# Embedding lookups with pairwise field dot products and a three-layer MLP

A Trainium2 kernel in raw Bass, and a series of changes to it. Each change is traced through the code, then its result is given.

Each fetch brings 128 embedding rows into SBUF: most by indirect gathers that gpsimd issues into the `rows` ring, three by single-row DMAs on the sync and scalar queues. The tensor engine transposes two fetches per loop `pair` into one bank of `xt_ps`, the vector engine copies them to `xt`, and `gram_pair` multiplies each sample's 32 field vectors with each other into `gram_ps`. Hot fields of the middle blocks skip the gather: one-hot masks select their rows by matmul into `hot_ps`, the scalar engine copies them to `hot_xt`, and `place` puts them into `xt`. Vector and scalar engines copy the dot products into `z`, and MLP stages for the first three blocks run at fixed pairs, while the last block runs as four sets of 32 samples. Counting semaphores order all engines, together with each queue's own order.

## The inputs

The reference program's inputs, by name, type and shape:

~~~text
dense_ctx: float32 [512, 16]
ids: int32 [512, 32]
tbl_0: float32 [12500, 256]
tbl_1: float32 [1000, 256]
tbl_2: float32 [1000, 256]
tbl_3: float32 [1250, 256]
tbl_4: float32 [12500, 256]
tbl_5: float32 [12500, 256]
tbl_6: float32 [12500, 256]
tbl_7: float32 [1000, 256]
tbl_8: float32 [12500, 256]
tbl_9: float32 [1000, 256]
tbl_10: float32 [1250, 256]
tbl_11: float32 [1250, 256]
tbl_12: float32 [1000, 256]
tbl_13: float32 [1250, 256]
tbl_14: float32 [1000, 256]
tbl_15: float32 [1000, 256]
tbl_16: float32 [12500, 256]
tbl_17: float32 [1250, 256]
tbl_18: float32 [12500, 256]
tbl_19: float32 [1250, 256]
tbl_20: float32 [12500, 256]
tbl_21: float32 [1250, 256]
tbl_22: float32 [1250, 256]
tbl_23: float32 [1000, 256]
tbl_24: float32 [1000, 256]
tbl_25: float32 [1250, 256]
tbl_26: float32 [1250, 256]
tbl_27: float32 [1250, 256]
tbl_28: float32 [1250, 256]
tbl_29: float32 [1250, 256]
tbl_30: float32 [1000, 256]
tbl_31: float32 [1000, 256]
W_top1: float32 [512, 512]
b_top1: float32 [512]
W_top2: float32 [512, 256]
b_top2: float32 [256]
W_top3: float32 [256, 1]
~~~

## The kernel

This version passes the check below.

~~~python
from contextlib import ExitStack
import concourse.bass as bass
from concourse import mybir
F32 = mybir.dt.float32
I32 = mybir.dt.int32
U8 = mybir.dt.uint8
ALU = mybir.AluOpType
ACT = mybir.ActivationFunctionType
P = 128
FIELDS = 32
QUADS = P // FIELDS
BATCH = 512
DIM = 256
CHUNKS = DIM // P
GROUPS = BATCH // QUADS
SLOTS = FIELDS // QUADS
H1 = 512
H2 = 256
N1 = H1 // P
N2 = H2 // P
DENSE = 16
ROW_BYTES = DIM * 4
BLOCK = 128
BLOCKS = BATCH // BLOCK
BLOCK_GROUPS = BLOCK // QUADS
HOTS = (0, 2, 2, 0)
HOT = max(HOTS)
HOT_CHUNKS = 8
HOT_BATCH = BATCH - BLOCK
UNIT = tuple((l, b) for b in range(BLOCKS - 1) for l in range(HOT - HOTS[b + 1], HOT))
UNITS = len(UNIT)
UNIT_STEPS = HOT_CHUNKS * CHUNKS
MASKS = 3
COLD = tuple(FIELDS - hot for hot in HOTS)
OWN = tuple(QUADS * cold for cold in COLD)
BLOCK_FETCHES = tuple(BLOCK_GROUPS - hot for hot in HOTS)
FIRST_FETCH = tuple(sum(BLOCK_FETCHES[:b]) for b in range(BLOCKS))
FETCHES = sum(BLOCK_FETCHES)
PAIRS = FETCHES // 2
RING = 10
PARTS = tuple((BLOCK_GROUPS * b + first, BLOCK_GROUPS * b + end) for b in range(BLOCKS)
              for first, end in (((0, 16), (16, 32)) if b < BLOCKS - 2 else
                                 ((0, 16), (16, 24), (24, 32)) if b < BLOCKS - 1 else
                                 ((0, 8), (8, 16), (16, 24), (24, 32))))
SET = 32
SETS = BLOCK // SET
FIRST_SET = len(PARTS) - SETS
HALF = FIELDS // 2
FOURS = HALF // QUADS
PACKED = FOURS + 1
ALONE = ((3, 15, 0), (2, 11, 60))
MOVED = ((1, 7, 20, 0), (0, 3, 24, 1))
DENSE_ALONE = 104
MOVES = len(ALONE) + len(MOVED)
SINGLE = (43, 83, 111)
SP_ROWS = 320
ACT_ROWS = P * len(SINGLE) - SP_ROWS
ACT_ROW_PAIRS = range(10, 42)
LOAD = 32
GATHERED = tuple(n for n in range(FETCHES) if n not in SINGLE)
FIRST_IDLE_PASSES = (26, 36)
WIDE = H2 // QUADS
TAIL = H2 + WIDE
FIRST_PAIR = tuple(first // 2 for first in FIRST_FETCH)
SETS_AT = {PAIRS - n: what for n, what in ((7, ("h1", 0)), (6, ("turn", 0)), (5, ("h2", 0)),
                                           (4, ("h1", 1)), (3, ("turn", 1)), (2, ("h2", 1)))}
def block_of(fetch):
    return max(b for b in range(BLOCKS) if fetch >= FIRST_FETCH[b])
def group_of(fetch):
    b = block_of(fetch)
    return BLOCK_GROUPS * b + fetch - FIRST_FETCH[b]
def groups_by(pair):
    fetch = 2 * pair + 2
    return group_of(fetch) if fetch < FETCHES else GROUPS
def last_pair(b):
    return (FIRST_FETCH[b] + BLOCK_FETCHES[b]) // 2 - 1
def placed_by(pair):
    return sum(HOTS[block_of(2 * n)] > 0 for n in range(pair + 1))
def dots_by_pair():
    at = {}
    for part, (_, end) in enumerate(PARTS[:-1]):
        ready = next(pair for pair in range(PAIRS) if groups_by(pair) >= end)
        if part >= FIRST_SET:
            first, pieces = ready + 1, ((0, 4), (4, 8))
        elif end == BLOCK_GROUPS * (BLOCKS - 1):
            first, pieces = ready + 2, ((0, 8),)
        elif end == BLOCK_GROUPS * (BLOCKS - 1) - 8:
            first, pieces = ready + 2, ((0, 4), (4, 8))
        else:
            first, pieces = ready + 2, ((0, 2), (2, 4), (4, 6), (6, 8))
        for i, piece in enumerate(pieces):
            at.setdefault(first + i, []).append((part, piece))
    return at
DOTS_AT = dots_by_pair()
MOVE_AT = {**{FIRST_PAIR[1] + 4 + n: ((0, n),) for n in range(MOVES)},
           **{FIRST_PAIR[2] + 4 + n: ((1, n),) for n in range(MOVES)},
           FIRST_PAIR[3] + 1: ((2, 0), (2, 1)), FIRST_PAIR[3] + 2: ((2, 2), (2, 3))}
def mlp_stages():
    at = {}
    for n in range(2 * N1):
        at.setdefault(26 + n, []).append(("h1", 0, n // 2, n % 2, 2))
    for m in range(N2):
        at.setdefault(35 + m, []).append(("h2", 0, m))
    at.setdefault(38, []).append(("y", 0))
    for m in range(N1):
        at.setdefault(FIRST_PAIR[2] + 9 + m, []).append(("h1", 1, m, 0, 1))
    for m in range(N2):
        at.setdefault(FIRST_PAIR[2] + 14, []).append(("h2", 1, m))
    at.setdefault(FIRST_PAIR[2] + 15, []).append(("y", 1))
    for m in range(N1):
        at.setdefault(FIRST_PAIR[3] + 4 + m, []).append(("h1", 2, m, 0, 1))
    for m in range(N2):
        at.setdefault(FIRST_PAIR[3] + 9, []).append(("h2", 2, m))
    at.setdefault(FIRST_PAIR[3] + 10, []).append(("y", 2))
    return at
MLP_AT = mlp_stages()
def lookups_by_pair():
    at = {}
    pair = 3
    for unit in range(UNITS):
        first = 0
        for steps in (3, 3, 3, 3, 4):
            at[pair] = (unit, first, first + steps)
            first += steps
            pair += 1
    return at
LOOKUP_AT = lookups_by_pair()
UNIT_END = {unit: pair for pair, (unit, _, end) in LOOKUP_AT.items() if end == UNIT_STEPS}
FIRST_USE = {l: min(n for n, (table, _) in enumerate(UNIT) if table == l) for l, _ in UNIT}
UNIT_START = {unit: pair for pair, (unit, first, _) in LOOKUP_AT.items() if first == 0}
TAIL_AT = 17
LOAD_AT = {TAIL_AT: ("tail",), 2: ("table", 1, 0), 3: ("table", 1, 1), 5: ("ids", 1),
           **{10 + n: ("w1_packed", n) for n in range(PACKED)}, 16: ("w2",),
           **{24 + n: ("w1", n) for n in range(SLOTS)}}
def tower_kernel(nc, ids, single_ids, hot_ids, hot_tables, tables, dense, w1, w1_packed, w2, vectors, tail, y):
    with ExitStack() as ctx:
        def sb(name, shape, dt=F32):
            return ctx.enter_context(nc.sbuf_tensor(name, shape, dt))
        def psum(name, shape):
            return ctx.enter_context(nc.psum_tensor(name, shape, F32))
        def sem(name):
            return ctx.enter_context(nc.semaphore(name))
        ids_sb = sb("ids_sb", [P, 2, FETCHES], I32)
        idx = sb("idx", [P, FETCHES], I32)
        ident = sb("ident", [P, P])
        rows = sb("rows", [P, RING, DIM])
        single_sb = sb("single_sb", [1, 2, SP_ROWS + ACT_ROWS], I32)
        row_at = sb("row_at", [1, SP_ROWS + ACT_ROWS], I32)
        single_rows = sb("single_rows", [P, len(SINGLE), DIM])
        hot_ids_sb = sb("hot_ids_sb", [P, BLOCKS - 1, HOT, BLOCK], I32)
        hot_number_i = sb("hot_number_i", [P, HOT_CHUNKS], I32)
        hot_number = sb("hot_number", [P, HOT_CHUNKS])
        hot_sb = sb("hot_sb", [P, HOT, HOT_CHUNKS, DIM])
        mask = sb("mask", [P, MASKS, HOT_CHUNKS, BLOCK])
        hot_xt = sb("hot_xt", [P, CHUNKS, HOT_BATCH, HOT])
        xt = sb("xt", [P, 2, CHUNKS, 2, QUADS, FIELDS])
        last_xt = sb("last_xt", [P, BLOCKS - 1, CHUNKS, HOT, QUADS, FIELDS])
        z = sb("z", [P, SLOTS, BATCH])
        z_alone = sb("z_alone", [P, BATCH - BLOCK])
        w1_sb = sb("w1_sb", [P, SLOTS, H1])
        w1_packed_sb = sb("w1_packed_sb", [P, PACKED, H1])
        w2_sb = sb("w2_sb", [P, N1, H2])
        vec_sb = sb("vec_sb", [P, N1 + 2 * N2])
        h1 = sb("h1", [P, N1, BLOCK])
        tail_sb = sb("tail_sb", [P, TAIL])
        set_sums = sb("set_sums", [P, SETS, P])
        set_h1 = sb("set_h1", [P, SETS, QUADS, SET])
        set_terms = sb("set_terms", [P, SETS, WIDE])
        set_parts = sb("set_parts", [P, SETS])
        first_row = sb("first_row", [P, SET])
        adder = sb("adder", [P, SET])
        h2 = sb("h2", [P, N2, BLOCK])
        y_row = sb("y_row", [1, BATCH])
        single_u8 = single_rows[:].bitcast(U8)
        tables_u8 = tables.rearrange("r d -> (r d)").bitcast(U8)
        b1 = vec_sb[:, 0:N1]
        b2 = vec_sb[:, N1:N1 + N2]
        w3 = vec_sb[:, N1 + N2:N1 + 2 * N2]
        b2_row = tail_sb[:, 0:H2]
        w3_wide = tail_sb[:, H2:TAIL]
        xt_ps = psum("xt_ps", [P, 2, CHUNKS, 2, P])
        gram_ps = psum("gram_ps", [P, 3, 16, FIELDS])
        hot_ps = psum("hot_ps", [P, 4, BLOCK])
        act_ps = psum("act_ps", [P, 4, BLOCK])
        dve_ps = psum("dve_ps", [P, 4, BLOCK])
        h1_ps = [act_ps[:, 0, :], dve_ps[:, 0, :], act_ps[:, 1, :], dve_ps[:, 1, :]]
        h2_ps = [act_ps[:, 2, :], dve_ps[:, 2, :]]
        y_ps = dve_ps[0:1, 3, :]
        last_ps = [xt_ps[:, PAIRS % 2, 0, 0, :], hot_ps[:, 0, :]]
        last_banks = [gram_ps[:, n].rearrange("p a b -> p (a b)")[:, 0:P]
                      for n in ((len(PARTS) - 2) % 3, (len(PARTS) - 3) % 3)]
        set_sum_ps = [hot_ps[:, 2, :]] * (SETS - 1) + [last_banks[0]]
        set_turned_ps = [hot_ps[:, 3, :]] * (SETS - 1) + [last_banks[1]]
        set_h2_ps = [act_ps[:, 3, 0:WIDE]] * (SETS - 1) + [dve_ps[:, 0, 0:WIDE]]
        set_y_ps = [xt_ps[0:1, n // (SETS - 1), 0, 0, SET * n:SET * (n + 1)] for n in range(SETS)]
        ids_loaded = sem("ids_loaded")
        single_loaded = sem("single_loaded")
        hot_ids_loaded = [sem(f"hot_ids_loaded_{n}") for n in range(BLOCKS - 1)]
        hot_loaded = [[sem(f"hot_loaded_{l}_{n}") for n in range(2)] for l in range(HOT)]
        dense_loaded = sem("dense_loaded")
        w1_loaded = sem("w1_loaded")
        w1_packed_loaded = sem("w1_packed_loaded")
        z_zeroed = sem("z_zeroed")
        dense_alone_loaded = sem("dense_alone_loaded")
        moved = [sem(f"moved_{b}") for b in range(BLOCKS - 1)]
        w2_loaded = sem("w2_loaded")
        vec_loaded = sem("vec_loaded")
        idx_ready = sem("idx_ready")
        row_summed = sem("row_summed")
        row_at_ready = sem("row_at_ready")
        ident_zeroed = sem("ident_zeroed")
        ident_ready = sem("ident_ready")
        numbered = sem("numbered")
        number_ready = sem("number_ready")
        mask_ready = sem("mask_ready")
        looked_up = sem("looked_up")
        hot_copied = sem("hot_copied")
        rows_landed = [sem(f"rows_landed_{n}") for n in range(RING)]
        single_landed = [sem(f"single_landed_{n}") for n in range(len(SINGLE))]
        transposed = sem("transposed")
        xt_ready = sem("xt_ready")
        xt_last_dve = sem("xt_last_dve")
        xt_last_act = sem("xt_last_act")
        hot_placed = sem("hot_placed")
        hot_placed_last = sem("hot_placed_last")
        gram_done = sem("gram_done")
        adder_ready = sem("adder_ready")
        tail_loaded = sem("tail_loaded")
        set_summed = sem("set_summed")
        set_copied = sem("set_copied")
        last_copied_dve = sem("last_copied_dve")
        set_turned = sem("set_turned")
        set_h1_act = sem("set_h1_act")
        last_h1_dve = sem("last_h1_dve")
        set_h2_done = sem("set_h2_done")
        set_parts_dve = sem("set_parts_dve")
        set_y_done = sem("set_y_done")
        z_dve = sem("z_dve")
        z_act = sem("z_act")
        h1_done = sem("h1_done")
        h1_act = sem("h1_act")
        h1_dve = sem("h1_dve")
        h2_done = sem("h2_done")
        h2_act = sem("h2_act")
        h2_dve = sem("h2_dve")
        y_done = sem("y_done")
        y_copied = sem("y_copied")
        y_stored = sem("y_stored")
        z_by_quad = z[:].rearrange("p s (g q) -> p q g s", q=QUADS)
        def copy_dots(copy, quads, part, piece):
            first, end = PARTS[part]
            for q, jq in [(q, jq) for q in quads for jq in range(QUADS)][piece[0]:piece[1]]:
                if first < BLOCK_GROUPS * (BLOCKS - 1):
                    last = copy(
                        z_by_quad[FIELDS * jq:FIELDS * (jq + 1), q, first:end, :].rearrange(
                            "p g (h s) -> p g h s", s=FOURS),
                        gram_ps[FIELDS * q:FIELDS * (q + 1), part % 3, 0:end - first, :].rearrange(
                            "p g (h j s) -> p j g h s", j=QUADS, s=FOURS)[:, jq])
                    continue
                lo = 1 if jq == 0 else 0
                last = copy(
                    z_by_quad[FIELDS * jq:FIELDS * (jq + 1), q, first:end, lo:SLOTS],
                    gram_ps[FIELDS * q:FIELDS * (q + 1), part % 3, 0:end - first, SLOTS * jq + lo:SLOTS * (jq + 1)])
            return last
        def copy_own(copy, pair, places):
            bank = pair % 2
            if not HOTS[block_of(2 * pair)]:
                return copy(xt[:, bank, :, places].rearrange("p k l q f -> p k (l q f)"),
                            xt_ps[:, bank, :, places].rearrange("p k l r -> p k (l r)"))
            b = block_of(2 * pair)
            return copy(xt[:, bank, :, places].rearrange("p k l q f -> p (k l) q f")[:, :, :, 0:COLD[b]],
                        xt_ps[:, bank, :, places, 0:OWN[b]].rearrange("p k l (q f) -> p (k l) q f", q=QUADS))
        def copy_shared(copy, fetch, ps, chunks, count):
            b = block_of(fetch)
            field = fetch - FIRST_FETCH[b]
            to = last_xt[:, b - 1, chunks, 0:HOTS[b]].rearrange("p k g q f -> p k (g q) f")
            return copy(to[:, :, :, field:field + count].rearrange("p k s f -> p k f s"), ps)
        def place_hot(copy, pair):
            s = QUADS * group_of(2 * pair) - BLOCK
            b = block_of(2 * pair)
            return copy(xt[:, pair % 2].rearrange("p k l q f -> p k (l q) f")[:, :, :, COLD[b]:FIELDS],
                        hot_xt[:, :, s:s + 2 * QUADS, HOT - HOTS[b]:HOT])
        def place_hot_last(copy, b):
            s = BLOCK * b - QUADS * HOTS[b]
            return copy(last_xt[:, b - 1, :, 0:HOTS[b]].rearrange("p k g q f -> p k (g q) f")[:, :, :, COLD[b]:FIELDS],
                        hot_xt[:, :, s:s + QUADS * HOTS[b], HOT - HOTS[b]:HOT])
        def fetch_rows(engine, kind, lo, hi):
            _, starts = nc.values_load_multi_w_load_instructions(
                row_at[:, lo:hi], engines=[kind], min_val=0, max_val=(tables.shape[0] - 1) * ROW_BYTES,
                skip_runtime_bounds_check_because="each DMA checks its own address against the table's end")
            for n, start in enumerate(starts):
                at, p = divmod(lo + n, P)
                yield engine.dma_start(single_u8[p:p + 1, at, :], tables_u8[bass.ds(start, ROW_BYTES)]
                                       ).then_inc(single_landed[at], 16)
        block = ctx.enter_context(nc.Block())
        @block.sync
        def _(sp):
            sp.dma_start(ids_sb[:], ids).then_inc(ids_loaded, 16)
            sp.dma_start(single_sb[:], single_ids).then_inc(single_loaded, 16)
            sp.wait_ge(row_at_ready, 1)
            for lo in range(0, SP_ROWS, LOAD):
                for _ in fetch_rows(sp, mybir.EngineType.SP, lo, min(lo + LOAD, SP_ROWS)):
                    pass
            sp.wait_ge(y_copied, BLOCKS + 1)
            sp.dma_start(y.rearrange("b o -> o b"), y_row[:]).then_inc(y_stored, 16)
            sp.wait_ge(y_stored, 16)
        @block.gpsimd
        def _(pool):
            nc.gpsimd.iota(hot_number_i[:], pattern=[[1, HOT_CHUNKS]], base=0,
                           channel_multiplier=HOT_CHUNKS).then_inc(numbered, 1)
            nc.gpsimd.memset(ident[:], 0.0).then_inc(ident_zeroed, 1)
            pool.wait_ge(ident_zeroed, 1)
            nc.gpsimd.affine_select(out=ident[:], in_=ident[:], compare_op=ALU.not_equal, fill=1.0,
                                    base=0, pattern=[[-1, P]], channel_multiplier=1).then_inc(ident_ready, 1)
            pool.wait_ge(idx_ready, 1)
            for n, fetch in enumerate(GATHERED):
                if n == RING:
                    pool.wait_ge(idx_ready, 2)
                if n >= RING:
                    pool.wait_ge(transposed, GATHERED[n - RING] + 1)
                pool.indirect_dma_start(rows[:, n % RING, :], None, tables,
                                        bass.IndirectOffsetOnAxis(idx[:, fetch:fetch + 1], 0)
                                        ).then_inc(rows_landed[n % RING], 16)
        @block.tensor
        def _(pe):
            def fetched(fetch):
                if fetch in SINGLE:
                    n = SINGLE.index(fetch)
                    pe.wait_ge(single_landed[n], 16 * P)
                    return single_rows[:, n, :]
                n = GATHERED.index(fetch)
                pe.wait_ge(rows_landed[n % RING], 16 * (n // RING + 1))
                return rows[:, n % RING, :]
            def transpose_fetch(fetch):
                x = fetched(fetch)
                for k in range(CHUNKS):
                    last = nc.tensor.transpose(xt_ps[:, fetch // 2 % 2, k, fetch % 2, :], x[:, P * k:P * (k + 1)],
                                               ident[:])
                last.then_inc(transposed, 1)
            def gram_group(g, group_xt):
                part = max(n for n in range(len(PARTS)) if g >= PARTS[n][0])
                at = g - PARTS[part][0]
                if at == 0 and part >= 3:
                    pe.wait_ge(z_dve, part - 2)
                    pe.wait_ge(z_act, part - 2)
                for k in range(CHUNKS):
                    for q in range(QUADS):
                        x = group_xt[:, k, q, :]
                        last = nc.tensor.matmul(gram_ps[FIELDS * q:FIELDS * (q + 1), part % 3, at, :],
                                                x, x, start=(k == 0), stop=(k == CHUNKS - 1))
                last.then_inc(gram_done, 1)
            def gram_fetch(fetch):
                gram_group(group_of(fetch), xt[:, fetch // 2 % 2, :, fetch % 2])
            def gram_last(b):
                pe.wait_ge(hot_placed_last, sum(hot > 0 for hot in HOTS[:b + 1]))
                for n in range(HOTS[b]):
                    gram_group(BLOCK_GROUPS * (b + 1) - HOTS[b] + n, last_xt[:, b - 1, :, n])
            def wait_placed(pair):
                if HOTS[block_of(2 * pair)]:
                    pe.wait_ge(hot_placed, placed_by(pair))
            def gram_pair(pair):
                pe.wait_ge(xt_ready, pair + 1)
                wait_placed(pair)
                for place in range(2):
                    gram_fetch(2 * pair + place)
                b = block_of(2 * pair)
                if HOTS[b] and pair == last_pair(b):
                    gram_last(b)
            def look_up(unit, first, end):
                l, b = UNIT[unit]
                for step in range(first, end):
                    k, c = divmod(step, HOT_CHUNKS)
                    if step == 0:
                        pe.wait_ge(mask_ready, unit + 1)
                        if unit:
                            pe.wait_ge(hot_copied, unit)
                    if unit == FIRST_USE[l] and k == 0 and c % (HOT_CHUNKS // 2) == 0:
                        pe.wait_ge(hot_loaded[l][2 * c // HOT_CHUNKS], 16)
                    last = nc.tensor.matmul(hot_ps[:, k, :], hot_sb[:, l, c, P * k:P * (k + 1)],
                                            mask[:, unit % MASKS, c, :],
                                            start=(c == 0), stop=(c == HOT_CHUNKS - 1))
                if end == UNIT_STEPS:
                    last.then_inc(looked_up, 1)
            def idle(passes):
                for _ in range(passes):
                    nc.tensor.transpose(hot_ps[:, 0, :], ident[:], ident[:])
            def h1_part(b, m, n, count):
                if n == 0:
                    if m == 0 and b:
                        pe.wait_ge(h2_act, b)
                    elif m == 1 and b:
                        pe.wait_ge(y_copied, b)
                    elif m >= 2:
                        pe.wait_ge(h1_dve if m % 2 else h1_act, 2 * b + 1)
                if n == 0 and m == 0:
                    parts = sum(end <= BLOCK_GROUPS * (b + 1) for _, end in PARTS)
                    pe.wait_ge(z_dve, parts)
                    pe.wait_ge(z_act, parts)
                    if b == 0:
                        pe.wait_ge(dense_alone_loaded, 16)
                        pe.wait_ge(w1_packed_loaded, 16 * PACKED)
                    pe.wait_ge(moved[b], 16 * MOVES)
                middle = PACKED - PACKED // count
                for s in range(middle * n, PACKED if n == count - 1 else middle):
                    samples = slice(BLOCK * b, BLOCK * (b + 1))
                    last = nc.tensor.matmul(h1_ps[m], w1_packed_sb[:, s, P * m:P * (m + 1)],
                                            z[:, FOURS + s, samples] if s < FOURS else z_alone[:, samples],
                                            start=(s == 0), stop=(s == PACKED - 1))
                if n == count - 1:
                    last.then_inc(h1_done, 1)
            def set_h1_sums(n):
                if n == 0:
                    pe.wait_ge(dense_loaded, 16)
                    pe.wait_ge(w1_loaded, 16 * SLOTS)
                    pe.wait_ge(hot_copied, UNITS)
                elif n < SETS - 1:
                    pe.wait_ge(set_h1_act, n)
                pe.wait_ge(z_dve, FIRST_SET + n + 1)
                pe.wait_ge(z_act, FIRST_SET + n + 1)
                first = BLOCK * (BLOCKS - 1) + SET * n
                for s in range(SLOTS):
                    for m in range(N1):
                        last = nc.tensor.matmul(set_sum_ps[n][SET * m:SET * (m + 1), :], z[:, s, first:first + SET],
                                                w1_sb[:, s, P * m:P * (m + 1)],
                                                start=(s == 0), stop=(s == SLOTS - 1))
                last.then_inc(set_summed, 1)
            def set_turn(n):
                if n == SETS - 1:
                    pe.wait_ge(last_copied_dve, 1)
                else:
                    pe.wait_ge(set_copied, n + 1)
                nc.tensor.transpose(set_turned_ps[n], set_sums[:, n, :], ident[:]).then_inc(set_turned, 1)
            def set_h2(n):
                if n == 0:
                    pe.wait_ge(tail_loaded, 16)
                    pe.wait_ge(adder_ready, 1)
                    pe.wait_ge(h2_act, BLOCKS - 1)
                elif n == SETS - 1:
                    pe.wait_ge(y_copied, BLOCKS - 1)
                else:
                    pe.wait_ge(set_parts_dve, n)
                for t in range(QUADS):
                    nc.tensor.matmul(set_h2_ps[n][SET * t:SET * (t + 1), :], first_row[:],
                                     b2_row[:, WIDE * t:WIDE * (t + 1)], start=True, stop=False)
                if n == SETS - 1:
                    pe.wait_ge(last_h1_dve, 1)
                else:
                    pe.wait_ge(set_h1_act, n + 1)
                for k in range(N1):
                    for t in range(QUADS):
                        last = nc.tensor.matmul(set_h2_ps[n][SET * t:SET * (t + 1), :], set_h1[:, n, k, :],
                                                w2_sb[:, k, WIDE * t:WIDE * (t + 1)],
                                                start=False, stop=(k == N1 - 1))
                last.then_inc(set_h2_done, 1)
            def set_y(n):
                pe.wait_ge(set_parts_dve, n + 1)
                nc.tensor.matmul(set_y_ps[n], set_parts[:, n:n + 1], adder[:]).then_inc(set_y_done, 1)
            def set_at(pair):
                if pair in SETS_AT:
                    kind, n = SETS_AT[pair]
                    if kind == "h1":
                        set_h1_sums(n)
                    elif kind == "turn":
                        set_turn(n)
                    else:
                        set_h2(n)
            def h2_part(b, m):
                if b == 0:
                    pe.wait_ge(w2_loaded, 16)
                pe.wait_ge(h1_act, 2 * b + 2)
                for k in (0, 2, 1, 3):
                    if m == 0 and k % 2:
                        pe.wait_ge(h1_dve, 2 * b + k // 2 + 1)
                    last = nc.tensor.matmul(h2_ps[m], w2_sb[:, k, P * m:P * (m + 1)],
                                            h1[:, k, :], start=(k == 0), stop=(k == N1 - 1))
                last.then_inc(h2_done, 1)
            def y_all(b):
                if b == 0:
                    pe.wait_ge(vec_loaded, 16)
                pe.wait_ge(h2_dve, b + 1)
                for m in reversed(range(N2)):
                    if m == 0:
                        pe.wait_ge(h2_act, b + 1)
                    last = nc.tensor.matmul(y_ps, w3[:, m:m + 1], h2[:, m, :],
                                            start=(m == N2 - 1), stop=(m == 0))
                last.then_inc(y_done, 1)
            def mlp_at(pair):
                for kind, *what in MLP_AT.get(pair, ()):
                    if kind == "h1":
                        h1_part(*what)
                    elif kind == "h2":
                        h2_part(*what)
                    else:
                        y_all(*what)
            pe.wait_ge(ident_ready, 1)
            idle(FIRST_IDLE_PASSES[0])
            for place in range(2):
                transpose_fetch(place)
            idle(FIRST_IDLE_PASSES[1])
            for pair in range(1, PAIRS - 1):
                for place in range(2):
                    transpose_fetch(2 * pair + place)
                gram_pair(pair - 1)
                if pair in LOOKUP_AT:
                    look_up(*LOOKUP_AT[pair])
                mlp_at(pair)
                set_at(pair)
            gram_pair(PAIRS - 2)
            transpose_fetch(FETCHES - 2)
            x = fetched(FETCHES - 1)
            pe.wait_ge(set_h1_act, 2)
            for k in range(CHUNKS):
                last = nc.tensor.transpose(last_ps[k], x[:, P * k:P * (k + 1)], ident[:])
            last.then_inc(transposed, 1)
            pe.wait_ge(xt_ready, PAIRS)
            wait_placed(PAIRS - 1)
            gram_fetch(FETCHES - 2)
            pe.wait_ge(xt_last_dve, 1)
            pe.wait_ge(xt_last_act, 1)
            gram_fetch(FETCHES - 1)
            set_h1_sums(SETS - 2)
            set_h1_sums(SETS - 1)
            set_turn(SETS - 2)
            set_turn(SETS - 1)
            set_y(0)
            set_y(1)
            set_h2(SETS - 2)
            set_h2(SETS - 1)
            set_y(SETS - 2)
            set_y(SETS - 1)
        def last_own(copy, k):
            return copy(xt[:, (PAIRS - 1) % 2, k, 1, :, 0:COLD[-1]],
                        last_ps[k][:, 0:OWN[-1]].rearrange("p (q f) -> p q f", q=QUADS))
        @block.vector
        def _(dve):
            dve.wait_ge(ids_loaded, 16)
            for lo, hi in ((0, RING + 1), (RING + 1, FETCHES)):
                nc.vector.tensor_tensor(idx[:, lo:hi], ids_sb[:, 0, lo:hi], ids_sb[:, 1, lo:hi],
                                        ALU.add).then_inc(idx_ready, 1)
            dve.wait_ge(single_loaded, 16)
            nc.vector.tensor_tensor(row_at[:], single_sb[:, 0, :], single_sb[:, 1, :],
                                    ALU.add).then_inc(row_summed, 1)
            dve.wait_ge(row_summed, 1)
            nc.vector.tensor_scalar(row_at[:], row_at[:], ROW_BYTES, None, ALU.mult).then_inc(row_at_ready, 1)
            nc.vector.memset(z_alone[:], 0.0).then_inc(z_zeroed, 1)
            nc.vector.memset(z[0:FIELDS, 0, BATCH - BLOCK:BATCH], 1.0).then_inc(z_zeroed, 1)
            dve.wait_ge(numbered, 1)
            nc.vector.tensor_copy(hot_number[:], hot_number_i[:]).then_inc(number_ready, 1)
            def make_mask(unit):
                l, b = UNIT[unit]
                if unit == 0:
                    dve.wait_ge(number_ready, 1)
                if unit == 0 or b != UNIT[unit - 1][1]:
                    dve.wait_ge(hot_ids_loaded[b], 16)
                if unit >= MASKS:
                    dve.wait_ge(looked_up, unit - MASKS + 1)
                for c in range(HOT_CHUNKS):
                    last = nc.vector.tensor_scalar(mask[:, unit % MASKS, c, :],
                                                   hot_ids_sb[:, b, l, :],
                                                   hot_number[:, c:c + 1], None, ALU.is_equal)
                last.then_inc(mask_ready, 1)
            def copy_pair(pair):
                dve.wait_ge(transposed, 2 * pair + 2)
                if HOTS[block_of(2 * pair)]:
                    copy_shared(nc.vector.tensor_copy, 2 * pair, xt_ps[:, pair % 2, :, :, OWN[block_of(2 * pair)]:P],
                                slice(0, CHUNKS), 2)
                copy_own(nc.vector.tensor_copy, pair, slice(0, 2)).then_inc(xt_ready, 1)
            def dots(part, piece):
                dve.wait_ge(gram_done, PARTS[part][1])
                last = copy_dots(nc.vector.tensor_copy, (0, 1), part, piece)
                if piece[1] == 8:
                    last.then_inc(z_dve, 1)
            def h1_relu(b, m):
                dve.wait_ge(h1_done, N1 * b + m + 1)
                nc.vector.tensor_scalar(h1[:, m, :], h1_ps[m], b1[:, m:m + 1], 0.0,
                                        ALU.add, ALU.max).then_inc(h1_dve, 1)
            def h2_relu(b):
                dve.wait_ge(h2_done, N2 * b + 2)
                nc.vector.tensor_scalar(h2[:, 1, :], h2_ps[1], b2[:, 1:2], 0.0,
                                        ALU.add, ALU.max).then_inc(h2_dve, 1)
            def y_copy(b):
                dve.wait_ge(y_done, b + 1)
                nc.vector.tensor_copy(y_row[:, BLOCK * b:BLOCK * (b + 1)], y_ps).then_inc(y_copied, 1)
            def set_sum_terms(n):
                if n == 0:
                    dve.wait_ge(tail_loaded, 16)
                dve.wait_ge(set_h2_done, n + 1)
                nc.vector.scalar_tensor_tensor(set_terms[:, n, :], set_h2_ps[n], 0.0, w3_wide, ALU.max, ALU.mult,
                                               accum_out=set_parts[:, n:n + 1]).then_inc(set_parts_dve, 1)
            def mlp_behind(pair):
                if SETS_AT.get(pair - 1, ("", 0))[0] == "h2":
                    set_sum_terms(SETS_AT[pair - 1][1])
                for kind, b, *what in MLP_AT.get(pair - 1, ()):
                    if kind == "h1" and what[0] % 2 and what[1] == what[2] - 1:
                        h1_relu(b, what[0])
                    elif kind == "h2" and what[0] == 1:
                        h2_relu(b)
                    elif kind == "y":
                        y_copy(b)
            for pair in range(PAIRS - 1):
                if pair == 2:
                    dve.wait_ge(vec_loaded, 16)
                mlp_behind(pair)
                copy_pair(pair)
                if pair == 0:
                    make_mask(0)
                    make_mask(1)
                for unit in range(2, UNITS):
                    if pair == UNIT_START[unit] - 2:
                        make_mask(unit)
                for part, piece in DOTS_AT.get(pair, ()):
                    dots(part, piece)
                if pair == UNIT_END[UNITS - 1]:
                    dve.wait_ge(ident_ready, 1)
                    for q in range(QUADS):
                        here = slice(SET * q, SET * (q + 1))
                        nc.vector.tensor_copy(adder[here, :], ident[here, here])
                    nc.vector.tensor_copy(first_row[:], ident[:, 0:1].to_broadcast([P, SET])
                                          ).then_inc(adder_ready, 1)
            part = len(PARTS) - 1
            dve.wait_ge(transposed, FETCHES - 1)
            copy_own(nc.vector.tensor_copy, PAIRS - 1, slice(0, 1)).then_inc(xt_ready, 1)
            dve.wait_ge(transposed, FETCHES)
            last_own(nc.vector.tensor_copy, 0).then_inc(xt_last_dve, 1)
            dots(part, (0, 8))
            set_sum_terms(1)
            n = SETS - 1
            dve.wait_ge(set_summed, SETS)
            nc.vector.tensor_copy(set_sums[:, n, :], set_sum_ps[n]).then_inc(last_copied_dve, 1)
            dve.wait_ge(set_turned, SETS)
            nc.vector.tensor_scalar(set_h1[:, n].rearrange("p m s -> p (m s)"), set_turned_ps[n], 0.0, None,
                                    ALU.max).then_inc(last_h1_dve, 1)
            set_sum_terms(SETS - 2)
            set_sum_terms(SETS - 1)
            first = BLOCK * (BLOCKS - 1)
            for half, (lo, hi) in enumerate(((0, SETS - 1), (SETS - 1, SETS))):
                dve.wait_ge(set_y_done, hi)
                nc.vector.tensor_copy(y_row[:, first + SET * lo:first + SET * hi],
                                      xt_ps[0:1, half, 0, 0, SET * lo:SET * hi]).then_inc(y_copied, 1)
        @block.scalar
        def _(act):
            hot_by_row = hot_tables.rearrange("l (p c) d -> l p c d", c=HOT_CHUNKS)
            def load_table(l, n):
                half = slice(n * HOT_CHUNKS // 2, (n + 1) * HOT_CHUNKS // 2)
                act.dma_start(hot_sb[:, l, half, :], hot_by_row[l, :, half, :]).then_inc(hot_loaded[l][n], 16)
            def load_ids(b):
                act.dma_start(hot_ids_sb[:, b].rearrange("p l n -> p (l n)"),
                              hot_ids[b:b + 1, :].to_broadcast([P, HOT * BLOCK])
                              ).then_inc(hot_ids_loaded[b], 16)
            act.wait_ge(ids_loaded, 16)
            load_ids(0)
            act.wait_ge(rows_landed[0], 16)
            load_table(UNIT[0][0], 0)
            load_table(UNIT[0][0], 1)
            act.dma_start(vec_sb[:], vectors).then_inc(vec_loaded, 16)
            act.wait_ge(z_zeroed, 1)
            act.dma_start(z_alone[DENSE_ALONE:DENSE_ALONE + DENSE, :], dense[0:DENSE, 0:BATCH - BLOCK]).then_inc(dense_alone_loaded, 16)
            act.wait_ge(z_zeroed, 2)
            act.dma_start(z[0:DENSE, 0, BATCH - BLOCK:BATCH], dense[0:DENSE, BATCH - BLOCK:BATCH]
                          ).then_inc(dense_loaded, 16)
            def move_dots(b, n):
                if n == 0:
                    parts = sum(end <= BLOCK_GROUPS * (b + 1) for _, end in PARTS)
                    act.wait_ge(z_dve, parts)
                    act.wait_ge(z_act, parts)
                samples = slice(BLOCK * b, BLOCK * (b + 1))
                if n < len(ALONE):
                    quad, count, first = ALONE[n]
                    to = z_alone[first:first + count * FOURS, samples]
                else:
                    quad, count, first, to_quad = MOVED[n - len(ALONE)]
                    first += FIELDS * to_quad
                    to = z[first:first + count, FOURS:SLOTS, samples]
                act.dma_start(to, z[FIELDS * quad:FIELDS * quad + count, 0:FOURS, samples]).then_inc(moved[b], 16)
            def load_at(pair):
                if pair in LOAD_AT:
                    kind, *what = LOAD_AT[pair]
                    act.wait_ge(transposed, 2 * pair)
                    if kind == "table":
                        load_table(*what)
                    elif kind == "ids":
                        load_ids(*what)
                    elif kind == "w1_packed":
                        act.dma_start(w1_packed_sb[:, what[0], :], w1_packed[:, what[0], :]
                                      ).then_inc(w1_packed_loaded, 16)
                    elif kind == "w1":
                        act.dma_start(w1_sb[:, what[0], :], w1[:, what[0], :]).then_inc(w1_loaded, 16)
                    elif kind == "tail":
                        act.dma_start(tail_sb[:], tail).then_inc(tail_loaded, 16)
                    else:
                        act.dma_start(w2_sb[:], w2.rearrange("(k p) n -> p k n", p=P)).then_inc(w2_loaded, 16)
            def all_rows():
                for lo in range(SP_ROWS, SP_ROWS + ACT_ROWS, LOAD):
                    yield from fetch_rows(act, mybir.EngineType.Activation, lo,
                                          min(lo + LOAD, SP_ROWS + ACT_ROWS))
            rows_left = all_rows()
            def some_rows(pair):
                if pair in ACT_ROW_PAIRS:
                    if pair == ACT_ROW_PAIRS[0]:
                        act.wait_ge(row_at_ready, 1)
                    for _ in range(ACT_ROWS // len(ACT_ROW_PAIRS)):
                        next(rows_left)
            def copy_looked_up(unit):
                l, b = UNIT[unit]
                act.wait_ge(looked_up, unit + 1)
                nc.scalar.copy(hot_xt[:, :, BLOCK * b:BLOCK * (b + 1), l], hot_ps[:, 0:CHUNKS, :]
                               ).then_inc(hot_copied, 1)
            def copy_set(n):
                act.wait_ge(set_summed, n + 1)
                nc.scalar.copy(set_sums[:, n, :], set_sum_ps[n]).then_inc(set_copied, 1)
            def set_relu(n):
                act.wait_ge(set_turned, n + 1)
                nc.scalar.activation(set_h1[:, n].rearrange("p m s -> p (m s)"), set_turned_ps[n],
                                     ACT.Relu).then_inc(set_h1_act, 1)
            def place(pair):
                if HOTS[block_of(2 * pair)]:
                    act.wait_ge(hot_copied, sum(HOTS[:block_of(2 * pair) + 1]))
                    act.wait_ge(gram_done, groups_by(pair - 2))
                    place_hot(nc.scalar.copy, pair).then_inc(hot_placed, 1)
                    b = block_of(2 * pair)
                    if 2 * pair == FIRST_FETCH[b]:
                        place_hot_last(nc.scalar.copy, b).then_inc(hot_placed_last, 1)
            def dots(part, piece):
                act.wait_ge(gram_done, PARTS[part][1])
                last = copy_dots(nc.scalar.copy, (2, 3), part, piece)
                if piece[1] == 8:
                    last.then_inc(z_act, 1)
            def h1_relu(b, m, wait=True):
                if wait:
                    act.wait_ge(h1_done, N1 * b + m + 1)
                nc.scalar.activation(h1[:, m, :], h1_ps[m], ACT.Relu, bias=b1[:, m:m + 1]).then_inc(h1_act, 1)
            def h2_relu(b):
                act.wait_ge(h2_done, N2 * b + 1)
                nc.scalar.activation(h2[:, 0, :], h2_ps[0], ACT.Relu, bias=b2[:, 0:1]).then_inc(h2_act, 1)
            def mlp_behind(pair):
                for kind, b, *what in MLP_AT.get(pair - 1, ()):
                    if kind == "h1" and what[0] % 2 == 0 and what[1] == what[2] - 1:
                        h1_relu(b, what[0])
                    elif kind == "h2" and what[0] == 0:
                        h2_relu(b)
                if pair - 1 in SETS_AT:
                    kind, n = SETS_AT[pair - 1]
                    if kind == "h1":
                        copy_set(n)
                    elif kind == "turn":
                        set_relu(n)
            for pair in range(PAIRS - 1):
                mlp_behind(pair)
                for unit in range(UNITS):
                    if UNIT_END[unit] == pair - 1:
                        copy_looked_up(unit)
                place(pair + 1)
                if pair == 2:
                    act.wait_ge(vec_loaded, 16)
                for part, piece in DOTS_AT.get(pair, ()):
                    dots(part, piece)
                for b, n in MOVE_AT.get(pair, ()):
                    move_dots(b, n)
                load_at(pair)
                some_rows(pair)
            part = len(PARTS) - 1
            act.wait_ge(transposed, FETCHES)
            last_own(nc.scalar.copy, 1).then_inc(xt_last_act, 1)
            dots(part, (0, 8))
            copy_set(SETS - 2)
            set_relu(SETS - 2)
def interaction_weights(w_top1, b_top1, order):
    import numpy as np
    out = np.zeros((QUADS, FIELDS, SLOTS, w_top1.shape[1]), w_top1.dtype)
    number = np.zeros((FIELDS, FIELDS), np.int64)
    i, j = np.triu_indices(FIELDS, k=1)
    number[i, j] = number[j, i] = np.arange(len(i))
    out[j // SLOTS, i, j % SLOTS] = w_top1[number[order[i], order[j]]]
    out[0, :DENSE, 0] = w_top1[len(i):]
    out[0, DENSE, 0] = b_top1
    return out.reshape(P, SLOTS, -1)
def packed_weights(w_top1, order):
    import numpy as np
    out = np.zeros((P, PACKED, w_top1.shape[1]), w_top1.dtype)
    number = np.zeros((FIELDS, FIELDS), np.int64)
    i, j = np.triu_indices(FIELDS, k=1)
    number[i, j] = number[j, i] = np.arange(len(i))
    alone = {quad: first for quad, _, first in ALONE}
    free = {quad: FIELDS * to + first for quad, _, first, to in MOVED}
    for a, b in zip(i, j):
        h, quad, s = b // HALF, b % HALF // FOURS, b % FOURS
        if h:
            at = (FIELDS * quad + a, s)
        elif quad in free:
            at = (free[quad] + a, s)
        else:
            at = (alone[quad] + FOURS * a + s, FOURS)
        out[at] = w_top1[number[order[a], order[b]]]
    out[DENSE_ALONE:DENSE_ALONE + DENSE, FOURS] = w_top1[len(i):]
    return out
def kernel(**inputs):
    import numpy as np
    import concourse.bacc as bacc
    from concourse.bass_utils import run_bass_kernel_spmd
    a = {name: np.asarray(x) for name, x in inputs.items()}
    tables = [a[f"tbl_{f}"] for f in range(FIELDS)]
    starts = np.cumsum([0] + [len(t) for t in tables[:-1]]).astype(np.int32)
    by_size = sorted(range(FIELDS), key=lambda f: len(tables[f]))
    order = np.array(sorted(by_size[HOT:]) + by_size[:HOT])
    sample = np.zeros((P, FETCHES), np.int64)
    field = np.zeros((P, FETCHES), np.int64)
    for fetch in range(FETCHES):
        b = block_of(fetch)
        width, own = COLD[b], OWN[b]
        sample[:own, fetch] = QUADS * group_of(fetch) + np.arange(own) // width
        field[:own, fetch] = order[np.arange(own) % width]
        sample[own:, fetch] = BLOCK * (b + 1) - (P - own) + np.arange(P - own)
        field[own:, fetch] = order[fetch - FIRST_FETCH[b]] if b else 0
    ids = np.stack([a["ids"][sample, field], starts[field]], axis=1)
    dense = np.zeros((FIELDS, BATCH), a["dense_ctx"].dtype)
    dense[:DENSE] = a["dense_ctx"].T
    arrays = {
        "ids": np.ascontiguousarray(ids),
        "single_ids": np.ascontiguousarray(ids[:, :, list(SINGLE)].transpose(1, 2, 0).reshape(1, 2, -1)),
        "hot_ids": np.ascontiguousarray(
            a["ids"][BLOCK:, order[FIELDS - HOT:]].reshape(BLOCKS - 1, BLOCK, HOT).transpose(0, 2, 1).reshape(BLOCKS - 1, -1)),
        "hot_tables": np.stack([np.concatenate([tables[f], np.zeros((P * HOT_CHUNKS - len(tables[f]), DIM),
                                                                    tables[f].dtype)]) for f in order[FIELDS - HOT:]]),
        "tables": np.concatenate(tables, axis=0),
        "dense": dense,
        "w1": interaction_weights(a["W_top1"], a["b_top1"], order),
        "w1_packed": packed_weights(a["W_top1"], order),
        "w2": np.ascontiguousarray(a["W_top2"]),
        "vectors": np.ascontiguousarray(np.concatenate(
            [a[n].reshape(-1, P) for n in ("b_top1", "b_top2", "W_top3")], axis=0).T),
    }
    tail = np.zeros((P, TAIL), a["b_top2"].dtype)
    tail[0, :H2] = a["b_top2"]
    tail[:, H2:] = np.repeat(a["W_top3"].reshape(QUADS, WIDE), SET, axis=0)
    arrays["tail"] = tail
    nc = bacc.Bacc("TRN2", target_bir_lowering=False, num_devices=1)
    args = [nc.dram_tensor(name, x.shape, mybir.dt.from_np(x.dtype), kind="ExternalInput").ap()
            for name, x in arrays.items()]
    y = nc.dram_tensor("y", (BATCH, 1), F32, kind="ExternalOutput").ap()
    tower_kernel(nc, *args, y)
    run = run_bass_kernel_spmd(nc, [arrays], core_ids=[0])
    return run.results[0]["y"]
~~~

## The check

Each version is built for the chip and then run in the instruction-level simulator with its race detector on. The run must end, and the outputs must be finite and agree with the reference within bounds. A version can fail by a data race (a PSUM bank conflict among them), a semaphore race, a deadlock, NaN or inf, wrong values, a read of memory that it has not written, or a refusal by the build. The simulator fills memory that was never written with NaN and refuses most reads of bytes that still belong to an earlier tile.

## Change 1, to the kernel above

~~~diff
--- before.py
+++ after.py
@@ -23,7 +23,7 @@
 BLOCK = 128
 BLOCKS = BATCH // BLOCK
 BLOCK_GROUPS = BLOCK // QUADS
-HOTS = (0, 2, 2, 0)
+HOTS = (0, 4, 4, 0)
 HOT = max(HOTS)
 HOT_CHUNKS = 8
 HOT_BATCH = BATCH - BLOCK
@@ -52,7 +52,8 @@
 MOVED = ((1, 7, 20, 0), (0, 3, 24, 1))
 DENSE_ALONE = 104
 MOVES = len(ALONE) + len(MOVED)
-SINGLE = (43, 83, 111)
+XT_SLOTS = 4
+SINGLE = (43, 83, 109)
 SP_ROWS = 320
 ACT_ROWS = P * len(SINGLE) - SP_ROWS
 ACT_ROW_PAIRS = range(10, 42)
@@ -108,18 +109,18 @@
         at.setdefault(FIRST_PAIR[2] + 14, []).append(("h2", 1, m))
     at.setdefault(FIRST_PAIR[2] + 15, []).append(("y", 1))
     for m in range(N1):
-        at.setdefault(FIRST_PAIR[3] + 4 + m, []).append(("h1", 2, m, 0, 1))
+        at.setdefault(FIRST_PAIR[3] + 5 + m, []).append(("h1", 2, m, 0, 1))
     for m in range(N2):
-        at.setdefault(FIRST_PAIR[3] + 9, []).append(("h2", 2, m))
-    at.setdefault(FIRST_PAIR[3] + 10, []).append(("y", 2))
+        at.setdefault(FIRST_PAIR[3] + 10, []).append(("h2", 2, m))
+    at.setdefault(FIRST_PAIR[3] + 11, []).append(("y", 2))
     return at
 MLP_AT = mlp_stages()
 def lookups_by_pair():
     at = {}
-    pair = 3
+    pair = 1
     for unit in range(UNITS):
         first = 0
-        for steps in (3, 3, 3, 3, 4):
+        for steps in (4, 4, 4, 4) if unit % 4 in (1, 2) else (5, 5, 6):
             at[pair] = (unit, first, first + steps)
             first += steps
             pair += 1
@@ -129,7 +130,7 @@
 FIRST_USE = {l: min(n for n, (table, _) in enumerate(UNIT) if table == l) for l, _ in UNIT}
 UNIT_START = {unit: pair for pair, (unit, first, _) in LOOKUP_AT.items() if first == 0}
 TAIL_AT = 17
-LOAD_AT = {TAIL_AT: ("tail",), 2: ("table", 1, 0), 3: ("table", 1, 1), 5: ("ids", 1),
+LOAD_AT = {TAIL_AT: ("tail",), 1: ("table", 1, 0), 2: ("table", 1, 1), 4: ("table", 2, 0), 5: ("table", 2, 1), 7: ("table", 3, 0), 8: ("table", 3, 1), 6: ("ids", 1),
            **{10 + n: ("w1_packed", n) for n in range(PACKED)}, 16: ("w2",),
            **{24 + n: ("w1", n) for n in range(SLOTS)}}
 def tower_kernel(nc, ids, single_ids, hot_ids, hot_tables, tables, dense, w1, w1_packed, w2, vectors, tail, y):
@@ -153,7 +154,7 @@
         hot_sb = sb("hot_sb", [P, HOT, HOT_CHUNKS, DIM])
         mask = sb("mask", [P, MASKS, HOT_CHUNKS, BLOCK])
         hot_xt = sb("hot_xt", [P, CHUNKS, HOT_BATCH, HOT])
-        xt = sb("xt", [P, 2, CHUNKS, 2, QUADS, FIELDS])
+        xt = sb("xt", [P, XT_SLOTS, CHUNKS, 2, QUADS, FIELDS])
         last_xt = sb("last_xt", [P, BLOCKS - 1, CHUNKS, HOT, QUADS, FIELDS])
         z = sb("z", [P, SLOTS, BATCH])
         z_alone = sb("z_alone", [P, BATCH - BLOCK])
@@ -263,12 +264,12 @@
                     gram_ps[FIELDS * q:FIELDS * (q + 1), part % 3, 0:end - first, SLOTS * jq + lo:SLOTS * (jq + 1)])
             return last
         def copy_own(copy, pair, places):
-            bank = pair % 2
+            bank, slot = pair % 2, pair % XT_SLOTS
             if not HOTS[block_of(2 * pair)]:
-                return copy(xt[:, bank, :, places].rearrange("p k l q f -> p k (l q f)"),
+                return copy(xt[:, slot, :, places].rearrange("p k l q f -> p k (l q f)"),
                             xt_ps[:, bank, :, places].rearrange("p k l r -> p k (l r)"))
             b = block_of(2 * pair)
-            return copy(xt[:, bank, :, places].rearrange("p k l q f -> p (k l) q f")[:, :, :, 0:COLD[b]],
+            return copy(xt[:, slot, :, places].rearrange("p k l q f -> p (k l) q f")[:, :, :, 0:COLD[b]],
                         xt_ps[:, bank, :, places, 0:OWN[b]].rearrange("p k l (q f) -> p (k l) q f", q=QUADS))
         def copy_shared(copy, fetch, ps, chunks, count):
             b = block_of(fetch)
@@ -278,7 +279,7 @@
         def place_hot(copy, pair):
             s = QUADS * group_of(2 * pair) - BLOCK
             b = block_of(2 * pair)
-            return copy(xt[:, pair % 2].rearrange("p k l q f -> p k (l q) f")[:, :, :, COLD[b]:FIELDS],
+            return copy(xt[:, pair % XT_SLOTS].rearrange("p k l q f -> p k (l q) f")[:, :, :, COLD[b]:FIELDS],
                         hot_xt[:, :, s:s + 2 * QUADS, HOT - HOTS[b]:HOT])
         def place_hot_last(copy, b):
             s = BLOCK * b - QUADS * HOTS[b]
@@ -350,7 +351,7 @@
                                                 x, x, start=(k == 0), stop=(k == CHUNKS - 1))
                 last.then_inc(gram_done, 1)
             def gram_fetch(fetch):
-                gram_group(group_of(fetch), xt[:, fetch // 2 % 2, :, fetch % 2])
+                gram_group(group_of(fetch), xt[:, fetch // 2 % XT_SLOTS, :, fetch % 2])
             def gram_last(b):
                 pe.wait_ge(hot_placed_last, sum(hot > 0 for hot in HOTS[:b + 1]))
                 for n in range(HOTS[b]):
@@ -522,14 +523,12 @@
             set_h1_sums(SETS - 1)
             set_turn(SETS - 2)
             set_turn(SETS - 1)
-            set_y(0)
-            set_y(1)
             set_h2(SETS - 2)
             set_h2(SETS - 1)
-            set_y(SETS - 2)
-            set_y(SETS - 1)
+            for n in range(SETS):
+                set_y(n)
         def last_own(copy, k):
-            return copy(xt[:, (PAIRS - 1) % 2, k, 1, :, 0:COLD[-1]],
+            return copy(xt[:, (PAIRS - 1) % XT_SLOTS, k, 1, :, 0:COLD[-1]],
                         last_ps[k][:, 0:OWN[-1]].rearrange("p (q f) -> p q f", q=QUADS))
         @block.vector
         def _(dve):
@@ -715,7 +714,7 @@
             def place(pair):
                 if HOTS[block_of(2 * pair)]:
                     act.wait_ge(hot_copied, sum(HOTS[:block_of(2 * pair) + 1]))
-                    act.wait_ge(gram_done, groups_by(pair - 2))
+                    act.wait_ge(gram_done, groups_by(pair - XT_SLOTS))
                     place_hot(nc.scalar.copy, pair).then_inc(hot_placed, 1)
                     b = block_of(2 * pair)
                     if 2 * pair == FIRST_FETCH[b]:
~~~

The change raises the middle blocks of `HOTS` to four hot fields, gives `xt` four slots, reschedules the lookups, table loads and third-block MLP stages, and groups the `set_y` calls. Two things are to be checked: whether `copy_own` and `place_hot` write an `xt` slot only after its last `gram_fetch` read, and whether every `LOOKUP_AT` unit reaches `hot_xt` before `place` reads it, without a circular wait.

`copy_own` for pair p waits for `transposed` of 2p+2 (2p+1 for the last pair). The tensor engine issues `gram_pair(p - 2)` before pair p's transposes, and the Trainium skill's page "TensorE: Matmul & The Clock Gate" has matmuls complete in program order. That count therefore covers `gram_pair(p - 4)`, the last reader of slot p % 4. `place(pair)` waits for `groups_by(pair - XT_SLOTS)`: `place(16)` needs 26 groups, which are pairs 0 to 12. The two writers fill separate fields, 0:28 and 28:32.

`UNITS` is 8, ending at pairs 3, 7, 11, 14, 17, 21, 25 and 28. The scalar engine copies each one pair later: unit 3 at pair 15, before `place(16)` waits for 4, and unit 7 at pair 29, before `place(30)` waits for 8.

Units 1, 2 and 3 start at pairs 4, 8 and 12, and the scalar queue has issued their tables by pairs 2, 5 and 8. `make_mask(7)` at pair 24 needs five finished units, reached at pair 17. No `set_h2` wait depends on the regrouped `set_y`, so no circle forms.

Verdict: it passes the check.

Result: the version passed the check.

## Change 2, on top of change 1

~~~diff
--- before.py
+++ after.py
@@ -23,7 +23,7 @@
 BLOCK = 128
 BLOCKS = BATCH // BLOCK
 BLOCK_GROUPS = BLOCK // QUADS
-HOTS = (0, 4, 4, 0)
+HOTS = (0, 4, 4, 2)
 HOT = max(HOTS)
 HOT_CHUNKS = 8
 HOT_BATCH = BATCH - BLOCK
@@ -120,6 +120,7 @@
     pair = 1
     for unit in range(UNITS):
         first = 0
+        pair = pair if unit < UNITS - 2 else max(pair, 31)
         for steps in (4, 4, 4, 4) if unit % 4 in (1, 2) else (5, 5, 6):
             at[pair] = (unit, first, first + steps)
             first += steps
@@ -130,7 +131,7 @@
 FIRST_USE = {l: min(n for n, (table, _) in enumerate(UNIT) if table == l) for l, _ in UNIT}
 UNIT_START = {unit: pair for pair, (unit, first, _) in LOOKUP_AT.items() if first == 0}
 TAIL_AT = 17
-LOAD_AT = {TAIL_AT: ("tail",), 1: ("table", 1, 0), 2: ("table", 1, 1), 4: ("table", 2, 0), 5: ("table", 2, 1), 7: ("table", 3, 0), 8: ("table", 3, 1), 6: ("ids", 1),
+LOAD_AT = {TAIL_AT: ("tail",), 1: ("table", 1, 0), 2: ("table", 1, 1), 4: ("table", 2, 0), 5: ("table", 2, 1), 7: ("table", 3, 0), 8: ("table", 3, 1), 6: ("ids", 1), 9: ("ids", 2),
            **{10 + n: ("w1_packed", n) for n in range(PACKED)}, 16: ("w2",),
            **{24 + n: ("w1", n) for n in range(SLOTS)}}
 def tower_kernel(nc, ids, single_ids, hot_ids, hot_tables, tables, dense, w1, w1_packed, w2, vectors, tail, y):
@@ -188,6 +189,7 @@
         h2_ps = [act_ps[:, 2, :], dve_ps[:, 2, :]]
         y_ps = dve_ps[0:1, 3, :]
         last_ps = [xt_ps[:, PAIRS % 2, 0, 0, :], hot_ps[:, 0, :]]
+        last_shared_ps = [xt_ps[:, PAIRS % 2, 0:1, 0:1, OWN[-1]:P], hot_ps[:, 0:1, OWN[-1]:P].unsqueeze(1)]
         last_banks = [gram_ps[:, n].rearrange("p a b -> p (a b)")[:, 0:P]
                       for n in ((len(PARTS) - 2) % 3, (len(PARTS) - 3) % 3)]
         set_sum_ps = [hot_ps[:, 2, :]] * (SETS - 1) + [last_banks[0]]
@@ -499,9 +501,15 @@
                 transpose_fetch(place)
             idle(FIRST_IDLE_PASSES[1])
             for pair in range(1, PAIRS - 1):
+                if pair >= 2:
+                    pe.wait_ge(xt_ready, pair - 1)
                 for place in range(2):
                     transpose_fetch(2 * pair + place)
-                gram_pair(pair - 1)
+                if pair > FIRST_PAIR[3]:
+                    gram_pair(pair - 1)
+                elif pair % 2 == 0:
+                    gram_pair(pair - 2)
+                    gram_pair(pair - 1)
                 if pair in LOOKUP_AT:
                     look_up(*LOOKUP_AT[pair])
                 mlp_at(pair)
@@ -519,6 +527,7 @@
             pe.wait_ge(xt_last_dve, 1)
             pe.wait_ge(xt_last_act, 1)
             gram_fetch(FETCHES - 1)
+            gram_last(BLOCKS - 1)
             set_h1_sums(SETS - 2)
             set_h1_sums(SETS - 1)
             set_turn(SETS - 2)
@@ -530,6 +539,8 @@
         def last_own(copy, k):
             return copy(xt[:, (PAIRS - 1) % XT_SLOTS, k, 1, :, 0:COLD[-1]],
                         last_ps[k][:, 0:OWN[-1]].rearrange("p (q f) -> p q f", q=QUADS))
+        def last_shared(copy, k):
+            return copy_shared(copy, FETCHES - 1, last_shared_ps[k], slice(k, k + 1), 1)
         @block.vector
         def _(dve):
             dve.wait_ge(ids_loaded, 16)
@@ -618,9 +629,12 @@
                                           ).then_inc(adder_ready, 1)
             part = len(PARTS) - 1
             dve.wait_ge(transposed, FETCHES - 1)
+            copy_shared(nc.vector.tensor_copy, FETCHES - 2, xt_ps[:, (PAIRS - 1) % 2, :, 0:1, OWN[-1]:P],
+                        slice(0, CHUNKS), 1)
             copy_own(nc.vector.tensor_copy, PAIRS - 1, slice(0, 1)).then_inc(xt_ready, 1)
             dve.wait_ge(transposed, FETCHES)
-            last_own(nc.vector.tensor_copy, 0).then_inc(xt_last_dve, 1)
+            last_own(nc.vector.tensor_copy, 0)
+            last_shared(nc.vector.tensor_copy, 0).then_inc(xt_last_dve, 1)
             dots(part, (0, 8))
             set_sum_terms(1)
             n = SETS - 1
@@ -759,7 +773,8 @@
                 some_rows(pair)
             part = len(PARTS) - 1
             act.wait_ge(transposed, FETCHES)
-            last_own(nc.scalar.copy, 1).then_inc(xt_last_act, 1)
+            last_own(nc.scalar.copy, 1)
+            last_shared(nc.scalar.copy, 1).then_inc(xt_last_act, 1)
             dots(part, (0, 8))
             copy_set(SETS - 2)
             set_relu(SETS - 2)
~~~

The change gives the last block two hot fields, adds `last_shared` copies and a final `gram_last`, and runs `gram_pair` two at a time up to `FIRST_PAIR[3]`. Two things are to be checked: whether each `xt` slot and `xt_ps` bank is rewritten only after its previous pair is consumed, and whether all of the last block's `last_xt` is written before `gram_last(BLOCKS - 1)` reads it.

`PAIRS` is 59 and `FIRST_PAIR[3]` is 44. Transposes of pair p wait for `xt_ready` of p-1, so the copies of pairs 0 to p-2 have emptied bank p % 2. Through pair 44, grams run at even pairs after that pair's transposes. When `copy_own(p)` sees `transposed` at 2p+2, grams through p-3 (even p) or p-2 (odd p) are complete, and slot p % 4 was last read by p-4. After 44 a gram follows every pair. `place` waits for `groups_by(pair - XT_SLOTS)`, the same reader.

The last block has fetches 88 to 117, one shared field each. `copy_pair` writes fields 0 to 27, and the added `copy_shared` writes field 28 ahead of the copy that brings `xt_ready` to 59. `last_shared` writes field 29, one chunk per engine, and carries the `xt_last_dve` and `xt_last_act` increments. Fields 30 and 31 come from `place_hot_last(3)` once `hot_copied` is 10; units 8 and 9 are copied at pairs 34 and 38. `gram_last` waits for `hot_placed_last` of 3, one per hot block, and its two groups bring `gram_done` to 128, as the last `dots` needs.

Verdict: it passes the check.

Result: the version passed the check.

## Change 3, on top of change 2

~~~diff
--- before.py
+++ after.py
@@ -106,13 +106,13 @@
     for m in range(N1):
         at.setdefault(FIRST_PAIR[2] + 9 + m, []).append(("h1", 1, m, 0, 1))
     for m in range(N2):
-        at.setdefault(FIRST_PAIR[2] + 14, []).append(("h2", 1, m))
-    at.setdefault(FIRST_PAIR[2] + 15, []).append(("y", 1))
+        at.setdefault(FIRST_PAIR[3] + 2, []).append(("h2", 1, m))
+    at.setdefault(FIRST_PAIR[3] + 3, []).append(("y", 1))
     for m in range(N1):
-        at.setdefault(FIRST_PAIR[3] + 5 + m, []).append(("h1", 2, m, 0, 1))
+        at.setdefault(FIRST_PAIR[3] + 4 + m, []).append(("h1", 2, m, 0, 1))
     for m in range(N2):
-        at.setdefault(FIRST_PAIR[3] + 10, []).append(("h2", 2, m))
-    at.setdefault(FIRST_PAIR[3] + 11, []).append(("y", 2))
+        at.setdefault(FIRST_PAIR[3] + 9, []).append(("h2", 2, m))
+    at.setdefault(FIRST_PAIR[3] + 10, []).append(("y", 2))
     return at
 MLP_AT = mlp_stages()
 def lookups_by_pair():
@@ -375,11 +375,11 @@
                     k, c = divmod(step, HOT_CHUNKS)
                     if step == 0:
                         pe.wait_ge(mask_ready, unit + 1)
-                        if unit:
-                            pe.wait_ge(hot_copied, unit)
+                        if unit > 1:
+                            pe.wait_ge(hot_copied, unit - 1)
                     if unit == FIRST_USE[l] and k == 0 and c % (HOT_CHUNKS // 2) == 0:
                         pe.wait_ge(hot_loaded[l][2 * c // HOT_CHUNKS], 16)
-                    last = nc.tensor.matmul(hot_ps[:, k, :], hot_sb[:, l, c, P * k:P * (k + 1)],
+                    last = nc.tensor.matmul(hot_ps[:, CHUNKS * (unit % 2) + k, :], hot_sb[:, l, c, P * k:P * (k + 1)],
                                             mask[:, unit % MASKS, c, :],
                                             start=(c == 0), stop=(c == HOT_CHUNKS - 1))
                 if end == UNIT_STEPS:
@@ -716,7 +716,8 @@
             def copy_looked_up(unit):
                 l, b = UNIT[unit]
                 act.wait_ge(looked_up, unit + 1)
-                nc.scalar.copy(hot_xt[:, :, BLOCK * b:BLOCK * (b + 1), l], hot_ps[:, 0:CHUNKS, :]
+                half = slice(CHUNKS * (unit % 2), CHUNKS * (unit % 2 + 1))
+                nc.scalar.copy(hot_xt[:, :, BLOCK * b:BLOCK * (b + 1), l], hot_ps[:, half, :]
                                ).then_inc(hot_copied, 1)
             def copy_set(n):
                 act.wait_ge(set_summed, n + 1)
~~~

The change alternates lookup units between two halves of `hot_ps`, relaxes the `hot_copied` wait by one unit, and shifts the later `MLP_AT` stages. Two things are to be checked: whether each half of `hot_ps` is copied out by `copy_looked_up` before a later unit or `set_sum_ps` writes it, and whether the shifted stages keep the order that the `h2_act` and `y_copied` waits in `h1_part` need.

`hot_ps` is `[P, 4, BLOCK]` in float32: 4 × 128 × 4 = 2048 bytes per partition, a single PSUM bank. Both halves lie in it. Unit 0 fills columns 0 and 1 and ends at pair 3, where its last matmul raises `looked_up` to 1 and releases `copy_looked_up(0)` on the scalar engine, a read over all 128 partitions.

Unit 1 starts at pair 4 and writes columns 2 and 3. It waits for `mask_ready` of 2, made at vector pair 0, and for `hot_loaded[1][0]`, a table DMA. Under `if unit > 1:` it waits for no `hot_copied`, and the grams of pair 4 wait only on the vector engine. Nothing orders its matmuls after the scalar read. The Trainium skill's page "PSUM — Partial Sum Buffer" says that two engines on one bank and quadrant collide even at disjoint bytes. Later units likewise leave the preceding unit's copy unordered. `set_sum_ps` is guarded by `hot_copied` of 10.

The shifted stages hold: `h2` at 46 and `y` at 47 precede `h1_part(2, 0)` at 48 and the `y_copied` wait of `h1_part(2, 1)` at 49. The bank conflict decides.

Verdict: it fails with a data race.

Result: the version failed with a data race.

~~~text
PsumBankConflict: PSUM bank conflict (core 0): PE WRITE(hot_ps) and the earlier Activation READ(hot_ps) both use PSUM bank 5, partitions 0-31, and nothing orders them: the earlier instruction is Activation instruction #9 and engine PE is only synchronized with Activation instructions through #0. Two engines may not access one 2048-byte PSUM bank within the same 32-partition quadrant at the same time, reads included and whether or not their bytes overlap (here partitions 0-127 on Activation and 0-127 on PE): the bank is one single-ported RAM per partition and the hardware does not arbitrate. On trn2 the NEFF runs to completion and NRT reports TRAINIUM_NC_ERROR_TYPE_PSUM_COLLISION (NRT_EXEC_COMPLETED_WITH_ERR, code 1004), a colliding read can return corrupted data and a colliding Activation or DVE write is mostly dropped; measured for every pairing of a PE write, an Activation read or write and a DVE read or write in one block, clean across quadrants and across banks. Order the two with a semaphore wait, or put them on different banks. (neuron-cc's scheduler fences such pairs, in a pass concourse does not run; Tile serializes the accesses to each PSUM bank.)
[cut]
~~~

## Change 4, on top of change 2

~~~diff
--- before.py
+++ after.py
@@ -93,7 +93,7 @@
             at.setdefault(first + i, []).append((part, piece))
     return at
 DOTS_AT = dots_by_pair()
-MOVE_AT = {**{FIRST_PAIR[1] + 4 + n: ((0, n),) for n in range(MOVES)},
+MOVE_AT = {**{FIRST_PAIR[1] + 5 + n: ((0, n),) for n in range(MOVES)},
            **{FIRST_PAIR[2] + 4 + n: ((1, n),) for n in range(MOVES)},
            FIRST_PAIR[3] + 1: ((2, 0), (2, 1)), FIRST_PAIR[3] + 2: ((2, 2), (2, 3))}
 def mlp_stages():
@@ -106,13 +106,13 @@
     for m in range(N1):
         at.setdefault(FIRST_PAIR[2] + 9 + m, []).append(("h1", 1, m, 0, 1))
     for m in range(N2):
-        at.setdefault(FIRST_PAIR[2] + 14, []).append(("h2", 1, m))
-    at.setdefault(FIRST_PAIR[2] + 15, []).append(("y", 1))
+        at.setdefault(FIRST_PAIR[3] + 2, []).append(("h2", 1, m))
+    at.setdefault(FIRST_PAIR[3] + 3, []).append(("y", 1))
     for m in range(N1):
-        at.setdefault(FIRST_PAIR[3] + 5 + m, []).append(("h1", 2, m, 0, 1))
+        at.setdefault(FIRST_PAIR[3] + 4 + m, []).append(("h1", 2, m, 0, 1))
     for m in range(N2):
-        at.setdefault(FIRST_PAIR[3] + 10, []).append(("h2", 2, m))
-    at.setdefault(FIRST_PAIR[3] + 11, []).append(("y", 2))
+        at.setdefault(FIRST_PAIR[3] + 9, []).append(("h2", 2, m))
+    at.setdefault(FIRST_PAIR[3] + 10, []).append(("y", 2))
     return at
 MLP_AT = mlp_stages()
 def lookups_by_pair():
@@ -281,7 +281,7 @@
         def place_hot(copy, pair):
             s = QUADS * group_of(2 * pair) - BLOCK
             b = block_of(2 * pair)
-            return copy(xt[:, pair % XT_SLOTS].rearrange("p k l q f -> p k (l q) f")[:, :, :, COLD[b]:FIELDS],
+            return copy(xt[:, pair % 2].rearrange("p k l q f -> p k (l q) f")[:, :, :, COLD[b]:FIELDS],
                         hot_xt[:, :, s:s + 2 * QUADS, HOT - HOTS[b]:HOT])
         def place_hot_last(copy, b):
             s = BLOCK * b - QUADS * HOTS[b]
@@ -353,7 +353,7 @@
                                                 x, x, start=(k == 0), stop=(k == CHUNKS - 1))
                 last.then_inc(gram_done, 1)
             def gram_fetch(fetch):
-                gram_group(group_of(fetch), xt[:, fetch // 2 % XT_SLOTS, :, fetch % 2])
+                gram_group(group_of(fetch), xt[:, fetch // 2 % 2, :, fetch % 2])
             def gram_last(b):
                 pe.wait_ge(hot_placed_last, sum(hot > 0 for hot in HOTS[:b + 1]))
                 for n in range(HOTS[b]):
~~~

The change delays the first block's moves by one pair, shifts later `MLP_AT` stages, and indexes `xt` modulo 2 in `place_hot` and `gram_fetch`. Two things are to be checked: whether `gram_fetch` reads the `xt` slot that `copy_own` and `place_hot` filled for that pair, and whether the `gram_done` wait in `place` covers the last read of the slot that `place_hot` writes.

`copy_own` still writes slot `pair % XT_SLOTS`, four slots, while `gram_fetch` now reads `xt[:, fetch // 2 % 2, :, fetch % 2]`. Pairs 0 and 1 agree. Pair 2 is copied to slot 2, but `gram_pair(2)` reads slot 0, which holds pair 0 until pair 4 arrives.

`gram_pair(2)` runs in tensor iteration 4, after that iteration's transposes of fetches 8 and 9 bring `transposed` to 10. `copy_own` for pair 4 waits for exactly 10 and writes slot 0. Its wait covers grams 0 and 1 from iteration 2, but not the matmuls of `gram_pair(2)` issued behind the transposes. The write to `xt` and that read are unordered. Even when the read comes first, it takes pair 0's rows, so the dot products are wrong as well; the race arises at pair 4, long before outputs are compared.

`place_hot` now writes slot `pair % 2`, but `place(16)` still waits for `groups_by(12)`, while `gram_pair(14)` also reads slot 0. That is a further unordered access, beginning with block 1's first pair, at scalar pair 15. The copy for pair 4 meets the fault first.

Verdict: it fails with a data race.

Result: the version failed with a data race.

~~~text
RaceCondition: Single-core race (core 0)
WRITE(xt) without proper synchronization with prior op READ(xt) which is PE instruction #131, but this WRITE is only synchronized with PE instructions through #130.
Prior Instruction I-1640 :  PE Matmult wait:S[xt_ready]>=3 out=[dt.float32@gram_ps_set+128:[[1536, 32], [1, 32]]] in=[dt.float32@xt_set:[[2048, 128], [1, 32]], dt.float32@xt_set:[[2048, 128], [1, 32]]] start_tensor_calc=True stop_tensor_calc=False tile_size=(128, 32) tile_position=(0, 0) 
Current Instruction I-3718 : DVE TensorCopy wait:S[transposed]>=10 out=[dt.float32@xt_set:[[2048, 128], [1, 512]]] in=[dt.float32@xt_ps_set:[[1024, 128], [1, 512]]]  update:S[xt_ready]++1
~~~
